# Top-token selection, relative-position attention and a spline feed-forward layer

A Trainium2 kernel in raw Bass, and a series of changes to it. Each change is traced through the code, then its result is given.

The program runs three stages one after another: `select_and_prepare` scores and orders the tokens, `attention` runs 12 heads over T = 525 kept tokens for each of 8 batches, and `spline_layers` computes the feed-forward part. In `attention` a batch has `STEPS = H * NT = 60` steps, one for each head and 128-row tile: the tensor engine writes scores into one of three 1024-column slots of the PSUM tensor `S`, VectorE takes the negated row maximum, and ScalarE writes the exponentials to `P`. The tensor engine then transposes `P` back into the same slot, ScalarE and VectorE split it into `PTH` and `PTL`, and a last group of matmuls weighs the values into `O`. A relative-position band is fetched by DMA into one half of `Z` per head. Most hand-overs in `attention` are ordered by a semaphore wrapped in `Count`, whose `at(b, k)` gives `b * per + (k + 1 + credit)`, while matmuls for projections of neighbouring batches run as jobs between the steps.

## The inputs

The reference program's inputs, by name, type and shape:

~~~text
x: float32 [8, 750, 192]
L0_tok_gamma: float32 [192]
L0_tok_beta: float32 [192]
L0_tok_w: float32 [192]
L0_tok_b: float32 [1]
L0_attn_qkv_w: float32 [576, 192]
L0_attn_qkv_b: float32 [576]
L0_attn_out_w: float32 [192, 192]
L0_attn_out_b: float32 [192]
L0_attn_rel_pos_emb: float32 [33, 16]
L0_ffn_w1: float32 [512, 192, 16]
L0_ffn_w2: float32 [192, 512, 16]
~~~

## The kernel

This version passes the check below. Parts that the changes do not touch are left out, as marked.

~~~python
import concourse.bass as bass
from concourse import mybir
from contextlib import ExitStack
F32 = mybir.dt.float32
F16 = mybir.dt.float16
BF16 = mybir.dt.bfloat16
I32 = mybir.dt.int32
U32 = mybir.dt.uint32
ALU = mybir.AluOpType
ACT = mybir.ActivationFunctionType
AX = mybir.AxisListType
B, N, D = 8, 750, 192
T = int(N * 0.7)
H, HD = 12, 16
R = 33
REL = 16
HID, CP = 512, 16
LN_EPS = 1e-5
INV_H = 13.0 / 8.0
TC = 6
TP = N // TC
NT = -(-T // 128)
TAIL = T - 128 * (NT - 1)
HALF = D // 2
NH2 = H // 2
WIN = 128 + 2 * REL
SKEW = WIN + 127
TOK = B * T
UT = 3
UN = 128 * UT
UNITS = -(-TOK // UN)
TOKP = UNITS * UN
KT1 = D * CP // 128
MC = HID // 128
WSCALE = 1024.0
class Chain:
    def __init__(self, engine, sem):
        self.engine, self.sem, self.n = engine, sem, 0
    def __call__(self, ins):
        self.n += 1
        ins.then_inc(self.sem, 1)
        self.engine.wait_ge(self.sem, self.n)
    def rewind(self):
        self.engine.sem_clear(self.sem)
        self.n = 0
def bcast(ap, n):
    return ap.unsqueeze(2).broadcast_to(list(ap.shape) + [n])
def select_and_prepare(nc, sb, pb, sem, x, gamma, beta, w, bias, w1, w2, scores_dram, sorted_dram,
                       p2_dram, ident, W1S, W2S, w1_unscale, w2_dram):
    X = sb("X", [TP, B, TC, D], F32)
    XC = sb("XC", [TP, TC, D], F32)
    SQ = sb("SQ", [TP, 2, TC, D], F32)
    PR = sb("PR", [TP, TC, D], F32)
# ... lines 54 to 69 left out
    ALLS = sb("ALLS", [TP, 2, N], F32)
# ... lines 71 to 76 left out
    ST = sb("ST", [128, 8192], F32)
# ... lines 78 to 81 left out
    PT = [pb(f"PT{i}", [128, 512], F32) for i in range(4)]
# ... lines 83 to 105 left out
    def w1_piece(m):
        return ST[:, (m % 2) * 4096:(m % 2) * 4096 + D * CP]
    def w2_piece():
        return ST[0:HALF, :]
    def turns():
        for m in range(MC):
            for f in range(KT1 // 4):
                yield m, f
        for oc in range(2):
            for f in range(MC * CP // 4):
                yield MC + oc, f
    TURNS = list(turns())
    W1F = KT1 // 4
    W2F = MC * CP // 4
    def turn_dst(piece, f, part):
        if piece < MC:
            return W1S[:, 4 * f:4 * f + 4, piece, part, :]
        return W2S[:, piece - MC, 4 * f:4 * f + 4, part, :]
    def turn_src(piece, i):
        if piece < MC:
            return PT[i % 4][:, :].rearrange("p (f n) -> p f n", f=4)
        return PT[i % 4][:, 0:4 * HALF].rearrange("p (f n) -> p f n", f=4)
    first_turn = [next(i for i, t in enumerate(TURNS) if t[0] == p) for p in range(MC + 2)]
    last_turn = [max(i for i, t in enumerate(TURNS) if t[0] == p) for p in range(MC + 2)]
    with nc.Block() as block:
        @block.sync
        def _(sp):
            def load_w1(m):
                sp.wait_ge(w_turned, last_turn[m - 2] + 1)
                sp.dma_start(w1_piece(m), w1[128 * m:128 * (m + 1), :, :].rearrange("o d k -> o (d k)"))\
                  .then_inc(w_in[m % 2], 16)
            def load_w2(oc):
                sp.wait_ge(w_turned, last_turn[MC + oc - 1] + 1)
                sp.dma_start(w2_piece(), w2[HALF * oc:HALF * (oc + 1), :, :].rearrange("o d k -> o (d k)"))\
                  .then_inc(w_in[0], 16)
            def store_w2(oc):
                sp.wait_ge(w_lo, last_turn[MC + oc] + 1)
                sp.wait_ge(w_hi, last_turn[MC + oc] + 1)
                sp.dma_start(w2_dram[oc], W2S[:, oc, :, :, :]).then_inc(p2_out, 16)
# ... lines 145 to 161 left out
            sp.dma_start(p2_dram.rearrange("(c p) -> p c", p=HALF), p2col[0:HALF, :],
                         allow_slow_non_contiguous=True).then_inc(p2_out, 16)
            store_w2(1)
            sp.wait_ge(p2_out, 48)
        @block.gpsimd
        def _(pool):
            nc.gpsimd.memset(ident[:, :], 0.0).then_inc(mask_built, 1)
            nc.gpsimd.memset(earlier[:, :, :], 1.0).then_inc(mask_built, 1)
            pool.wait_ge(mask_built, 2)
# ... lines 171 to 175 left out
            nc.gpsimd.iota(row0[:, :].rearrange("p (b c) -> p b c", c=TC), pattern=[[N, B], [0, TC]], base=0,
                           channel_multiplier=0, allow_small_or_imprecise_dtypes=True).then_inc(tie_mask, 1)
            for b in range(B):
                pool.wait_ge(place_ready, b + 1)
# ... lines 180 to 213 left out
        def _(pe):
            pe.wait_ge(ident_ready, 1)
            for i, (piece, f) in enumerate(TURNS):
# ... lines 217 to 220 left out
                for g in range(4):
# ... lines 222 to 229 left out
                    else:
                        v = w2_piece().rearrange("o (m d k) -> o m d k", m=MC, k=CP)
                        last = nc.tensor.transpose(PT[i % 4][:, HALF * g:HALF * (g + 1)],
                                                   v[:, k // CP, :, k % CP], ident[0:HALF, 0:HALF])
                last.then_inc(w_turned, 1)
        @block.vector
        def _(dve):
# ... lines 237 to 242 left out
            def squares(b):
                dve.wait_ge(squared, b + 1)
                nc.vector.tensor_reduce(s_sq[:, b * TC:(b + 1) * TC], SQ[:, b % 2, :, :], AX.X, ALU.add)\
                  .then_inc(dve_chain, 1)
                chain.n += 1
# ... lines 248 to 273 left out
            chain(nc.vector.tensor_tensor(s_dot[:, :], s_dot[:, :], s_r[:, :], ALU.mult))
            nc.vector.tensor_scalar(score[:, :], s_dot[:, :], c0[:, 0:1], None, ALU.add).then_inc(score_ready, 1)
            dve.wait_ge(score_ready, 1)
            def row_scale(piece):
# ... lines 278 to 304 left out
            def ranks(b):
# ... lines 306 to 315 left out
                chain(nc.vector.tensor_tensor(above[:, s], above[:, s], ties[:, s], ALU.add))
                nc.vector.tensor_tensor(place[:, s], above[:, s], row0[:, s], ALU.add).then_inc(place_ready, 1)
            row_scale(0)
            dve.wait_ge(tie_mask, 2)
# ... lines 320 to 331 left out
    def __init__(self, sem, per, credit=0):
        self.sem, self.per, self.credit = sem, per, credit
    def at(self, b, k):
        return b * self.per + (k + 1 + self.credit)
def attention(nc, sb, pb, sem, qkv_w, qkv_b, out_w, out_b, rel, sorted_dram, parts_dram, skew_dram, h2_dram,
              x2_dram, ident):
    STEPS = H * NT
    KB = T // 5
    NJ = T // KB
    SCALE = HD ** -0.5
    JA = NJ // 2 + 1
    PSCALE = 2.0 ** 14
    Q, KLO, KHI = range(3)
    COPIES = ((0, 0, 0, 1, 1, 2), (0, 1, 2, 0, 1, 0))
    STACK = 6 * HD
    HF0 = (T + 1) // 2
    QKS = sb("QKS", [STACK, 3, H, T], BF16)
    P = sb("P", [128, 2, T], F32)
    zero = P[:, :, :].rearrange("p a t -> p (a t)")[:, 0:NT * 127]
    PTH = sb("PTH", [KB, 3, NJ * 128], F16)
    PTL = sb("PTL", [KB, 3, NJ * 128], F16)
    DS = sb("DS", [128, H, NT, R], F32)
    V = sb("V", [KB, NJ, D], F32)
    VS = sb("VS", [KB, NJ, H, 3 * HD], BF16)
    U = sb("U", [128, 2, NT, WIN], F32)
    Z = sb("Z", [128, 2, NT, WIN], F32)
# ... lines 358 to 369 left out
    XP = sb("XP", [HALF, 3, 3, 2, T], BF16)
    wnat = sb("wnat", [HALF, 8, D], F32)
    WT = sb("WT", [HALF, 2, 3 * D], F32)
    WoT = sb("WoT", [HALF, 2, D], F32)
    ET = sb("ET", [HALF, R], F32)
    hm = sb("hm", [HALF, NH2], F32)
    EB = sb("EB", [HALF, NH2, R], F32)
# ... lines 377 to 379 left out
    ssum = sb("ssum", [128, NT], F32)
    mean = sb("mean", [128, NT], F32)
    vsum = sb("vsum", [128, NT], F32)
    var = sb("var", [128, NT], F32)
    rstd = sb("rstd", [128, NT], F32)
    nt_ = sb("nt_", [128, NT], F32)
    mhalf = sb("mhalf", [128, NT], F32)
    nmax = sb("nmax", [128, 4], F32)
    rs = sb("rs", [128, 2, NT], F32)
    rinv = sb("rinv", [128, 2, NT], F32)
    S = pb("S", [128, 3 * 1024], F32)
    O = pb("O", [128, 512], F32)
    spare = pb("spare", [128, 512], F32)
    CR = 3
    scored = Count(sem("scored"), STEPS, 1)
    maxed = Count(sem("maxed"), STEPS)
    exped = Count(sem("exped"), STEPS, CR)
    turned = Count(sem("turned"), 2 * STEPS, CR)
    hi_ready = Count(sem("hi_ready"), STEPS, CR)
    lo_ready = Count(sem("lo_ready"), STEPS, CR)
    weighed = Count(sem("weighed"), STEPS, CR)
    rec_done = Count(sem("rec_done"), H, 1)
    normed = Count(sem("normed"), 2 * H, 2)
    att_ready = Count(sem("att_ready"), 2 * H, 1)
    u_ready = Count(sem("u_ready"), H)
    u_part = Count(sem("u_part"), H)
    u_out = [Count(sem(f"u_out{i}"), 16 * H // 2) for i in range(2)]
    z_in = [Count(sem(f"z_in{i}"), 16 * H // 2) for i in range(2)]
    ht_in = Count(sem("ht_in"), 32)
    hres_ready = Count(sem("hres_ready"), 1, 1)
    values_split = Count(sem("values_split"), 2)
    job_done = sem("job_done")
    job_free = sem("job_free")
    JPRO, JBODY, JSETUP = 19, 25, 5
# ... lines 414 to 417 left out
    xn_ready = sem("xn_ready")
    split1 = Count(sem("split1"), 3)
    split2 = Count(sem("split2"), 3)
    split3 = Count(sem("split3"), 3)
    split4 = Count(sem("split4"), 3)
    keys_shifted = Count(sem("keys_shifted"), 4)
    parts_out = Count(sem("parts_out"), 16 * 3)
    stack_in = [Count(sem(f"stack_in{i}"), 16 * 18) for i in range(2)]
    rows_out = Count(sem("rows_out2"), 16 * 4, 16)
    setup_in = sem("setup_in")
    shifts_ready = sem("shifts_ready")
# ... lines 429 to 433 left out
    def settle(eng):
        eng.sem_inc(stood, 1)
    def tile_rows(i):
        return 128 if i < NT - 1 else TAIL
    V_JOBS = [("V", j) for j in range(3)]
    FIRST_JOBS = [("X", 0), ("X", 1), ("X", 2)] + [("QK", j) for j in range(8)] + [("D", i) for i in range(NT)] + \
        V_JOBS
    P_JOBS = [("X", 0), ("X", 1), ("X", 2)] + [("QK", j) for j in range(8)] + V_JOBS + \
        [("D", i) for i in range(NT)]
    E_JOBS = [("A", 0), ("A", 1), ("A", 2)] + [("O", i) for i in range(3)]
    JOB_STEP = {job: k + 1 for k, job in enumerate(E_JOBS)}
# ... lines 445 to 448 left out
    def jobs_before(b):
        return JSETUP + JPRO + b * JBODY
    def jobs_of(b, more):
        base = jobs_before(b)
        jobs = [(kind, j, base + k, b - 1) for k, (kind, j) in enumerate(E_JOBS)]
        if more:
            jobs += [(kind, j, base + 6 + k, b + 1) for k, (kind, j) in enumerate(P_JOBS)]
        return jobs
    def halves(k):
        return (0, HF0) if k == 0 else (HF0, T)
    def setup_bank(k):
        return S[:, 512 * (k % 6):512 * (k % 6 + 1)]
    def pe_job(pe, kind, j, base, b, setup=False):
        if not setup:
            PJ = spare
            pe.wait_ge(job_free, base)
        else:
            PJ = setup_bank(base)
            needs = {"W": 0, "X": 0, "QK": JSETUP + 3, "D": JSETUP + 7, "V": JSETUP + 16}[kind]
            if max(needs, base - 5) > 0:
                pe.wait_ge(job_free, max(needs, base - 5))
            if (kind, j) == ("D", 0):
                pe.wait_ge(shifts_ready, 1)
        if kind in "XA" and j == 2:
            settle(pe)
        if kind == "W":
            if j < 4:
                c, lo, hi = j // 2, 4 * (j % 2), 4 if j % 2 == 0 else 6
                for g in range(lo, hi):
                    last = nc.tensor.transpose(PJ[0:HALF, (g - lo) * HALF:(g - lo + 1) * HALF],
                                               wnat[:, g, c * HALF:(c + 1) * HALF], ident[0:HALF, 0:HALF])
            else:
                for g in range(4):
                    c, o = g // 2, g % 2
                    last = nc.tensor.transpose(PJ[0:HALF, g * HALF:(g + 1) * HALF],
                                               wnat[:, 6 + o, c * HALF:(c + 1) * HALF], ident[0:HALF, 0:HALF])
        elif kind in "XA":
            src = xn if kind == "X" else attn
            if kind == "X" and j == 0:
                pe.wait_ge(xn_ready, norm_no(b, 0))
            if j < 2:
                for i in range(NT - 1):
                    last = nc.tensor.transpose(PJ[0:HALF, i * 128:(i + 1) * 128],
                                               src[:, i, j * HALF:(j + 1) * HALF], ident[:, :])
            else:
                for c in range(2):
                    last = nc.tensor.transpose(PJ[0:HALF, c * TAIL:(c + 1) * TAIL],
                                               src[0:TAIL, NT - 1, c * HALF:(c + 1) * HALF],
                                               ident[0:TAIL, 0:TAIL])
        elif kind == "QK":
            oc, (lo, hi) = j // 2, halves(j % 2)
            for c in range(2):
                last = nc.tensor.matmul(PJ[0:HALF, 0:hi - lo], WT[:, c, oc * HALF:(oc + 1) * HALF],
                                        xT[:, c, lo:hi], start=(c == 0), stop=(c == 1))
        elif kind == "D":
            m = tile_rows(j)
            for c in range(2):
                last = nc.tensor.matmul(PJ[0:m, c * NH2 * R:(c + 1) * NH2 * R], qf[:, c, 128 * j:128 * j + m],
                                        EB[:, :, :].rearrange("p h r -> p (h r)"), start=True, stop=True)
        elif kind == "V":
            for g in range(2 * j, min(2 * j + 2, NJ)):
                for c in range(2):
                    last = nc.tensor.matmul(PJ[0:KB, (g % 2) * D:(g % 2 + 1) * D], xT[:, c, KB * g:KB * (g + 1)],
                                            WT[:, c, 2 * D:3 * D], start=(c == 0), stop=(c == 1))
        else:
            for i in range(2 * j, min(2 * j + 2, NT)):
                m = tile_rows(i)
                for c in range(2):
                    last = nc.tensor.matmul(PJ[0:m, (i % 2) * D:(i % 2 + 1) * D], aT[:, c, 128 * i:128 * i + m],
                                            WoT[:, c, :], start=(c == 0), stop=(c == 1))
        last.then_inc(job_done, 1)
    def pe_score(pe, b, n):
        h, i = divmod(n, NT)
        m, t0 = tile_rows(i), 128 * i
        w0, w1 = max(0, t0 - REL), min(T, t0 + 128 + REL)
        if n == 0 or n == NH2 * NT:
            s = stack_in[h // NH2]
            pe.wait_ge(s.sem, s.at(b, 16 * 18 - 1))
        if i == 0:
            pe.wait_ge(z_in[h % 2].sem, z_in[h % 2].at(b, 16 * (h // 2) + 15))
        pe.wait_ge(lo_ready.sem, lo_ready.at(b, n - 3))
        base = (n % 3) * 1024
        q = QKS[:, Q, h, t0:t0 + m]
        cuts = [(lo, hi) for lo, hi in ((0, min(w1, 512)), (512, w1)) if lo < hi]
        for lo, hi in cuts:
            nc.tensor.matmul(S[0:m, base + lo:base + hi], q, QKS[:, KLO, h, lo:hi], start=True, stop=False)
            z0 = max(lo, w0)
            last = nc.tensor.matmul(S[0:m, base + z0:base + hi], ident[0:m, 0:m],
                                    Z[0:m, h % 2, i, z0 - t0 + REL:hi - t0 + REL], start=False, stop=True)
        for lo, hi in ((w1, 512), (512, T)):
            if lo >= w1 and lo < hi:
                last = nc.tensor.matmul(S[0:m, base + lo:base + hi], q, QKS[:, KHI, h, lo:hi],
                                        start=True, stop=True)
        last.then_inc(scored.sem, 1)
    def pe_turn(pe, b, n):
        m = tile_rows(n % NT)
        pe.wait_ge(exped.sem, exped.at(b, n))
        if m < 128:
            settle(pe)
        for j in range(NJ):
            col = (n % 3) * 1024 + 512 + 128 * (j - JA)
            last = nc.tensor.transpose(S[0:KB, col:col + m],
                                       P[0:m, n % 2, KB * j:KB * (j + 1)], ident[0:m, 0:m])
            if j in (JA - 1, NJ - 1):
                last.then_inc(turned.sem, 1)
    def pe_weigh(pe, b, n):
        h, i = divmod(n, NT)
        m = tile_rows(i)
        if i == 0:
            pe.wait_ge(normed.sem, normed.at(b, 2 * h - 1))
        if i == 0 and h % NH2 == 0:
            pe.wait_ge(values_split.sem, values_split.at(b, h // NH2))
        pe.wait_ge(lo_ready.sem, lo_ready.at(b, n))
        o = i * 3 * HD
        for j in range(NJ):
            nc.tensor.matmul(O[0:m, o:o + 3 * HD], PTH[:, n % 3, 128 * j:128 * j + m], VS[:, j, h, :],
                             start=(j == 0), stop=False)
            last = nc.tensor.matmul(O[0:m, o:o + 2 * HD], PTL[:, n % 3, 128 * j:128 * j + m],
                                    VS[:, j, h, 0:2 * HD], start=False, stop=(j == NJ - 1))
        last.then_inc(weighed.sem, 1)
    def read_job(eng, kind, j, base, b, setup=False):
        PJ = setup_bank(base) if setup else spare
        eng.wait_ge(job_done, base + 1)
        if kind == "W":
            if j < 4:
                c, lo, hi = j // 2, 4 * (j % 2), 4 if j % 2 == 0 else 6
                ins = nc.scalar.activation(WT[:, c, lo * HALF:hi * HALF], PJ[0:HALF, 0:(hi - lo) * HALF], ACT.Copy)
            else:
                ins = nc.scalar.activation(WoT[:, :, :].rearrange("p c n -> p (c n)"), PJ[0:HALF, 0:4 * HALF],
# ... lines 578 to 608 left out
    def norm_no(b, which):
        if which == 0:
            return 2 * b + 1
        return 2 * B + 1 if isinstance(b, int) and b == B - 1 else 2 * b + 4
# ... lines 613 to 620 left out
    def norm_square(act, b, which):
        act.wait_ge(centred, norm_no(b, which))
        nc.scalar.activation(xn[:, :, :], xc[:, :, :], ACT.Square).then_inc(squared, 1)
    def norm_sum(dve, b, which):
        dve.wait_ge(squared, norm_no(b, which))
        nc.vector.tensor_reduce(vsum[:, :], xn[:, :, :], AX.X, ALU.add).then_inc(vsummed, 1)
    def norm_root(pool, chain, b, which):
        pool.wait_ge(vsummed, norm_no(b, which))
# ... lines 629 to 635 left out
    def norm_scale(dve, b, which):
        dve.wait_ge(vsummed, norm_no(b, which))
        dve.wait_ge(rstd_ready, norm_no(b, which))
        nc.vector.tensor_tensor(xn[:, :, :], xc[:, :, :], bcast(rstd[:, :], D), ALU.mult)\
          .then_inc(xn_ready, 1)
    def whole(t):
        return t[:, :, :].rearrange("p c t -> p (c t)")
    SRC = (qf, kl, kf)
    REST = (qr, kl, kf)
    def part(s, k):
        return XP[:, s, k, :, :].rearrange("p c t -> p (c t)")
    def split_a(act, b, s, base):
        if s == Q:
            act.wait_ge(job_free, base + 3 + 4)
        else:
            act.wait_ge(keys_shifted.sem, keys_shifted.at(b, 1 if s == KLO else 3))
        if s == Q:
            act.wait_ge(parts_out.sem, b * 48)
        nc.scalar.activation(part(s, 0), whole(SRC[s]), ACT.Copy).then_inc(split1.sem, 1)
    def split_b(dve, b, s):
        dve.wait_ge(split1.sem, split1.at(b, s))
        nc.vector.tensor_tensor(whole(REST[s]), whole(SRC[s]), part(s, 0), ALU.subtract).then_inc(split2.sem, 1)
    def split_c(act, b, s):
        act.wait_ge(split2.sem, split2.at(b, s))
        nc.scalar.activation(part(s, 1), whole(REST[s]), ACT.Copy).then_inc(split3.sem, 1)
    def split_d(dve, b, s):
        dve.wait_ge(split3.sem, split3.at(b, s))
        nc.vector.tensor_tensor(part(s, 2), whole(REST[s]), part(s, 1), ALU.subtract).then_inc(split4.sem, 1)
    def act_exp(act, b, n):
        h, i = divmod(n, NT)
        m = tile_rows(i)
        act.wait_ge(maxed.sem, maxed.at(b, n))
        act.wait_ge(turned.sem, turned.at(b, 2 * n - 3))
        if i == 0:
            act.wait_ge(rec_done.sem, rec_done.at(b, max(0, h - 1) - 1))
        nc.scalar.activation(P[0:m, n % 2, :], S[0:m, (n % 3) * 1024:(n % 3) * 1024 + T], ACT.Exp,
                             bias=nmax[0:m, n % 4:n % 4 + 1], accum_out=rs[0:m, h % 2, i:i + 1])\
          .then_inc(exped.sem, 1)
    def turned_tile(t, n, m, j0, j1):
        lo = (n % 3) * 1024 + 512 + 128 * (j0 - JA) if t is S else (n % 3) * NJ * 128 + 128 * j0
        flat = t[0:KB, :] if t is S else t[:, :, :].rearrange("p s t -> p (s t)")
        cut = flat[:, lo:lo + (j1 - j0) * 128]
        return cut if m == 128 else cut.rearrange("p (j t) -> p j t", t=128)[:, :, 0:m]
    def split_high(act, b, n):
        m = tile_rows(n % NT)
        act.wait_ge(weighed.sem, weighed.at(b, n - 3))
        for k, (j0, j1) in enumerate(((0, JA), (JA, NJ))):
# ... lines 683 to 686 left out
    def split_low(dve, b, n):
        m = tile_rows(n % NT)
        dve.wait_ge(hi_ready.sem, hi_ready.at(b, n))
        nc.vector.scalar_tensor_tensor(turned_tile(PTL, n, m, 0, NJ), turned_tile(S, n, m, 0, NJ), PSCALE,
                                       turned_tile(PTH, n, m, 0, NJ), ALU.mult, ALU.subtract)\
          .then_inc(lo_ready.sem, 1)
    def split_values(dve, chain, b, half, k):
        v = V[:, :, half * HALF:(half + 1) * HALF].rearrange("p j (h d) -> p j h d", d=HD)
        vs = [VS[:, :, half * NH2:(half + 1) * NH2, q * HD:(q + 1) * HD] for q in range(3)]
        if k == 0:
            if not (isinstance(b, int) and b == 0):
                dve.wait_ge(weighed.sem, weighed.at(b - 1, (half + 1) * NH2 * NT - 1))
            chain(nc.vector.tensor_copy(vs[0], v))
        elif k == 1:
            chain(nc.vector.tensor_tensor(v, v, vs[0], ALU.subtract))
        elif k == 2:
            chain(nc.vector.tensor_copy(vs[1], v))
        else:
            nc.vector.tensor_tensor(vs[2], v, vs[1], ALU.subtract).then_inc(values_split.sem, 1)
    def dve_max(dve, b, n):
        m = tile_rows(n % NT)
        dve.wait_ge(scored.sem, scored.at(b, n))
        nc.vector.tensor_reduce(nmax[0:m, n % 4:n % 4 + 1], S[0:m, (n % 3) * 1024:(n % 3) * 1024 + T], AX.X,
                                ALU.max, negate=True).then_inc(maxed.sem, 1)
    def dve_norm(dve, b, h):
        dve.wait_ge(exped.sem, exped.at(b, h * NT + NT - 1))
        nc.vector.reciprocal(rinv[:, h % 2, :], rs[:, h % 2, :]).then_inc(rec_done.sem, 1)
        dve.wait_ge(rec_done.sem, rec_done.at(b, h))
        dve.wait_ge(weighed.sem, weighed.at(b, h * NT + NT - 1))
        parts = O[:, 0:NT * 3 * HD].rearrange("p (i k d) -> p i d k", k=3, d=HD)
        nf = NT - 1
        for rows, i0, i1 in ((128, 0, nf), (TAIL, nf, NT)):
            nc.vector.tensor_reduce(attn[0:rows, i0:i1, h * HD:(h + 1) * HD], parts[0:rows, i0:i1, :, :], AX.X, ALU.add)\
              .then_inc(normed.sem, 1)
        dve.wait_ge(normed.sem, normed.at(b, 2 * h + 1))
        for rows, i0, i1 in ((128, 0, nf), (TAIL, nf, NT)):
            nc.vector.scalar_tensor_tensor(attn[0:rows, i0:i1, h * HD:(h + 1) * HD], attn[0:rows, i0:i1, h * HD:(h + 1) * HD],
                                           1.0 / PSCALE, bcast(rinv[0:rows, h % 2, i0:i1], HD), ALU.mult,
                                           ALU.mult).then_inc(att_ready.sem, 1)
# ... lines 726 to 730 left out
        nc.gpsimd.tensor_copy(U[:, h % 2, :, 0:R], DS[:, h, :, :]).then_inc(u_part.sem, 1)
        nc.gpsimd.tensor_copy(U[:, h % 2, :, R:WIN], DS[:, h, :, R - 1:R].broadcast_to([128, NT, WIN - R]))\
          .then_inc(u_ready.sem, 1)
    def store_rows(sp, b, h):
        sp.wait_ge(u_part.sem, u_part.at(b, h))
        sp.wait_ge(u_ready.sem, u_ready.at(b, h))
        settle(sp)
        z = z_in[h % 2]
        sp.wait_ge(z.sem, z.at(b, 16 * (h // 2) - 1))
        sp.dma_start(skew_dram[h % 2, :, :, 127:SKEW], U[:, h % 2, :, :]).then_inc(u_out[h % 2].sem, 16)
    def load_band(sp, b, h):
        u = u_out[h % 2]
        sp.wait_ge(u.sem, u.at(b, 16 * (h // 2) + 15))
        settle(sp)
        if not (isinstance(b, int) and b * STEPS + (h - 1) * NT <= 0):
            sp.wait_ge(scored.sem, scored.at(b, (h - 1) * NT - 1))
        rows = skew_dram[h % 2]
        src = bass.AP(tensor=rows.tensor, offset=rows.offset + 127,
                      ap=[[NT * SKEW - 1, 128], [SKEW, NT], [1, WIN]])
        sp.dma_start(Z[:, h % 2, :, :], src).then_inc(z_in[h % 2].sem, 16)
    def row0_of(b):
        return b * N
    def load_tokens(sp, b):
        rows = sorted_dram[bass.ds(b * N, T), :] if not isinstance(b, int) else sorted_dram[b * N:b * N + T, :]
        sp.dma_start(ht[:, 0:NT - 1, :], rows[0:128 * (NT - 1), :].rearrange("(i p) d -> p i d", p=128))\
          .then_inc(ht_in.sem, 16)
        sp.dma_start(ht[0:TAIL, NT - 1, :], rows[128 * (NT - 1):T, :]).then_inc(ht_in.sem, 16)
    def store_parts(sp, b):
        for c in range(2):
            sp.wait_ge(stack_in[c].sem, b * 16 * 18)
        for s in range(3):
            sp.wait_ge(split4.sem, split4.at(b, s))
            sp.dma_start(parts_dram[s].rearrange("k c p t -> p k c t"), XP[:, s, :, :, :]).then_inc(parts_out.sem, 16)
    def load_stack(sp, b, c):
        for s in range(3):
            for g, k in enumerate(COPIES[0 if s == Q else 1]):
                sp.dma_start(QKS[g * HD:(g + 1) * HD, s, c * NH2:(c + 1) * NH2, :],
                             parts_dram[s, k, c].rearrange("(h d) t -> d h t", d=HD)).then_inc(stack_in[c].sem, 16)
    def store_results(sp, b):
# ... lines 770 to 776 left out
    def residual(pool, b):
        pool.wait_ge(ht_in.sem, ht_in.at(b, 31))
        pool.wait_ge(job_free, jobs_before(b) + 6)
        settle(pool)
        nc.gpsimd.tensor_tensor(hres[:, :, :], ht[:, :, :], bo[:, :].unsqueeze(1).broadcast_to([128, NT, D]),
                                ALU.add).then_inc(hres_ready.sem, 1)
    def shift_keys(pool, b, base, high):
        if high:
# ... lines 785 to 792 left out
    def loop_batches(eng, turn, chain=None):
        with eng.Fori(0, B - 1) as b:
            turn(b, True)
            if chain:
                chain.rewind()
        turn(B - 1, False)
    with nc.Block() as block:
        @block.sync
        def _(sp):
            sp.dma_start(wnat[:, 0:6, :], qkv_w.rearrange("(j p) d -> p j d", p=HALF)).then_inc(setup_in, 16)
            sp.dma_start(wnat[:, 6:8, :], out_w.rearrange("(j p) d -> p j d", p=HALF)).then_inc(setup_in, 16)
            sp.dma_start(bqk[:, :], qkv_b[0:4 * HALF].rearrange("(j p) -> p j", p=HALF),
                         allow_slow_non_contiguous=True).then_inc(setup_in, 16)
            sp.dma_start(bv[:, :], qkv_b[2 * D:3 * D].partition_broadcast(128)).then_inc(setup_in, 16)
            sp.dma_start(bo[:, :], out_b.partition_broadcast(128)).then_inc(setup_in, 16)
            for h in range(NH2):
                sp.dma_start(ET[h * HD:(h + 1) * HD, :], rel.rearrange("r d -> d r"),
                             allow_slow_non_contiguous=True).then_inc(setup_in, 16)
            sp.sem_inc(rows_out.sem, 16)
            sp.wait_ge(zeros_ready, 2)
# ... lines 813 to 828 left out
            def turn(b, more):
# ... lines 830 to 840 left out
                if more:
                    store_parts(sp, b + 1)
                    sp.wait_ge(parts_out.sem, parts_out.at(b + 1, 47))
                    sp.wait_ge(scored.sem, scored.at(b, NH2 * NT - 1))
                    load_stack(sp, b + 1, 0)
                if more:
                    store_rows(sp, b + 1, 0)
                    store_rows(sp, b + 1, 1)
                    load_band(sp, b + 1, 0)
                    sp.wait_ge(scored.sem, scored.at(b, STEPS - 1))
                    load_stack(sp, b + 1, 1)
                    load_band(sp, b + 1, 1)
# ... lines 853 to 902 left out
        def _(act):
# ... lines 904 to 920 left out
            def turn(b, more):
                for n in range(STEPS + 1):
                    if n >= 1:
                        split_high(act, b, n - 1)
                    if n < STEPS:
                        act_exp(act, b, n)
                    for kind, k, base, of in jobs_of(b, more):
# ... lines 928 to 931 left out
                    if more:
                        if n == 16:
                            norm_square(act, b + 1, 0)
                        for f, s, at in ((split_a, Q, 29), (split_c, Q, 33), (split_a, KLO, 42), (split_a, KHI, 43),
                                         (split_c, KLO, 46), (split_c, KHI, 47)):
                            if n == at:
                                f(act, b + 1, s, *([jobs_before(b) + 6] if f is split_a else []))
# ... lines 939 to 942 left out
            loop_batches(act, turn)
        @block.tensor
        def _(pe):
            pe.sem_inc(scored.sem, 1)
            pe.sem_inc(turned.sem, CR)
            pe.sem_inc(weighed.sem, CR)
            pe.wait_ge(setup_in, 16 * 11)
            pe.wait_ge(tables, 5)
            for j in range(JSETUP):
                pe_job(pe, "W", j, j, 0, True)
            for k, (kind, j) in enumerate(FIRST_JOBS):
                pe_job(pe, kind, j, JSETUP + k, 0, True)
            pe.wait_ge(job_free, JSETUP + JPRO)
            def turn(b, more):
                for n in range(STEPS + 2):
                    if n < STEPS:
                        pe_score(pe, b, n)
                    if 1 <= n <= STEPS:
                        pe_turn(pe, b, n - 1)
                    for kind, k, base, of in jobs_of(b, more):
                        if JOB_STEP[kind, k] == n:
                            if (kind, k) == ("A", 0):
                                pe.wait_ge(att_ready.sem, att_ready.at(b - 1, 2 * H - 1))
                            if (kind, k) == ("D", 0):
                                pe.wait_ge(u_ready.sem, u_ready.at(b, H - 1))
                            pe_job(pe, kind, k, base, of)
                    if n >= 2:
                        pe_weigh(pe, b, n - 2)
                if not more:
                    pe.wait_ge(att_ready.sem, att_ready.at(b, 2 * H - 1))
                    for k, (kind, j) in enumerate(E_JOBS):
                        pe_job(pe, kind, j, jobs_before(b) + 6 + k, b)
            loop_batches(pe, turn)
        @block.vector
        def _(dve):
            chain = Chain(dve, dve_chain)
            dve.sem_inc(lo_ready.sem, CR)
            dve.sem_inc(rec_done.sem, 1)
            dve.sem_inc(normed.sem, 2)
            dve.sem_inc(att_ready.sem, 1)
            dve.wait_ge(tables, 5)
            dve.wait_ge(zeros_ready, 2)
            dve.wait_ge(setup_in, 16 * 11)
            norm_centre(dve, chain, 0, 0)
            norm_sum(dve, 0, 0)
            norm_scale(dve, 0, 0)
            split_b(dve, 0, Q)
            for k, (kind, j) in enumerate(V_JOBS):
                read_job(dve, kind, j, JSETUP + 16 + k, 0, True)
            split_d(dve, 0, Q)
            split_b(dve, 0, KLO)
            split_b(dve, 0, KHI)
            split_d(dve, 0, KLO)
            split_d(dve, 0, KHI)
            dve.wait_ge(job_free, JSETUP + 19)
# ... lines 998 to 1000 left out
            def turn(b, more):
                for n in range(STEPS + 2):
                    if n < STEPS:
                        dve_max(dve, b, n)
                    if 1 <= n <= STEPS:
                        split_low(dve, b, n - 1)
                    if n in (4, 6, 8, 11):
# ... lines 1008 to 1052 left out
def spline_layers(nc, sb, pb, sem, h2_dram, x2_dram, w2_dram, p2_dram, W1S, w1_unscale, ident, out):
    FN = 4 * UN
    ROUND4 = 1.5 * 2.0 ** 25
    A, BB = "A", "B"
    CH = [A, BB, 0, 1, 2, 3]
    W2S = sb("W2S3", [128, 2, MC * CP, 2, HALF], F16)
    E = sb("E", [128, 2, 2, CP, UN], F16)
    TT = sb("TT", [128, 4, UN], F32)
    P2 = sb("P2", [128, 4, UN], F32)
    QQ = sb("QQ", [128, 4, UN], F32)
    Q2 = sb("Q2", [128, 4, UN], F32)
    C16 = sb("C16", [128, 2, 4, UN], F16)
    SH = sb("SH", [128, 2, 4, UN], F16)
    SL = sb("SL", [128, 2, 4, UN], F16)
    Y = sb("Y", [128, UN], F32)
# ... lines 1068 to 1080 left out
    PX = pb("PX", [128, 512], F32)
# ... lines 1082 to 1108 left out
    def groups(ch):
        return 2 if ch == BB else 4
    def slot(ch):
        return {A: 0, BB: 1}[ch] if isinstance(ch, str) else ch % 2
    def settle(eng):
        eng.sem_inc(stood, 1)
    def pe_x(pe, u, part):
# ... lines 1116 to 1122 left out
        for i in range(UT):
            src = x2l[:, i, 0:128] if part == 0 else xb[:, i, :, :].rearrange("p d a -> p (d a)")
            last = nc.tensor.transpose(PX[:, i * 128:(i + 1) * 128], src, ident[:, :])
        last.then_inc(xt_done, 1)
    def pe_l1(pe, u, ch):
        if ch == A and not (isinstance(u, int) and u == 0):
            pe.wait_ge(hid_ready, MC * u)
        e = slot(ch)
        for g in range(groups(ch)):
            pe.wait_ge(basis_ready, group0(u, ch) + g + 1)
            for r in range(4):
                k = 4 * g + r
                kt = k if ch == A else CP + k
                for m in range(MC):
# ... lines 1137 to 1140 left out
                    last = nc.tensor.matmul(o, W1S[:, kt, m, 1, :], E[:, e, 0, k, :], start=False, stop=last_k)
            last.then_inc(group_used, 1)
        if ch == BB:
            pe.wait_ge(group_used, group0(u, ch) + groups(ch))
            pe.sem_inc(l1_done, 1)
    def pe_l2(pe, u, m):
        if m == 0 and not (isinstance(u, int) and u == 1):
            pe.wait_ge(sum_ready, u - 1)
        for g in range(4):
            pe.wait_ge(basis_ready, group0(u, m) + g + 1)
            for r in range(4):
                k = 4 * g + r
                for i in range(UT):
# ... lines 1154 to 1159 left out
                    last = nc.tensor.matmul(L2[:, o + D:o + 2 * D], E[:, m % 2, 1, k, t], W2S[:, :, m * CP + k, 0, :],
                                            start=False, stop=last_k)
            last.then_inc(group_used, 1)
        if m == MC - 1:
            pe.wait_ge(group_used, group0(u, m) + 4)
# ... lines 1165 to 1175 left out
    def clamp(dve, u, ch):
# ... lines 1177 to 1179 left out
        else:
            dve.wait_ge(hid_ready, MC * (u - 1) + ch + 1)
            src = hid[:, ch, :]
        nc.vector.tensor_scalar(Y[:, :], src, 8.0, -8.0, ALU.min, ALU.max).then_inc(y_ready, 1)
    def front_1(dve, u, ch):
        n = no(u, ch)
        dve.wait_ge(t_ready, n + 1)
        nc.vector.tensor_scalar(C16[:, slot(ch), :, :], TT[:, :, :], ROUND4, -ROUND4, ALU.add, ALU.add)\
          .then_inc(c_ready, 1)
        dve.wait_ge(c_ready, n + 1)
        nc.vector.tensor_tensor(TT[:, :, :], TT[:, :, :], C16[:, slot(ch), :, :], ALU.subtract).then_inc(d_ready, 1)
    def front_2(dve, u, ch):
        dve.wait_ge(a_ready, no(u, ch) + 1)
        nc.vector.tensor_scalar(QQ[:, :, :], TT[:, :, :], 1.0, -1.0, ALU.min, ALU.add).then_inc(q_ready, 1)
    def front_3(dve, u, ch):
        dve.wait_ge(sq_ready, no(u, ch) + 1)
        nc.vector.scalar_tensor_tensor(P2[:, :, :], TT[:, :, :], 2.0, P2[:, :, :], ALU.subtract, ALU.mult)\
          .then_inc(p3_ready, 1)
    def front_4(dve, u, ch):
        n = no(u, ch)
        dve.wait_ge(p3_ready, n + 1)
        dve.wait_ge(q3_ready, n + 1)
        nc.vector.tensor_tensor(Q2[:, :, :], Q2[:, :, :], P2[:, :, :], ALU.subtract).then_inc(b_ready, 1)
    def mask(dve, u, ch, g):
        s = slot(ch)
        to = gB[:, g:g + 1] if ch == BB else 4.0 * g
        nc.vector.tensor_scalar(E[:, s, 1, 4 * g:4 * g + 4, :], C16[:, s, :, :], to, None, ALU.is_equal).then_inc(masked, 1)
# ... lines 1207 to 1232 left out
    def hidden(dve, u):
        dve.wait_ge(l1_done, u + 1)
        for m in range(MC):
            nc.vector.tensor_scalar(hid[:, m, :], L1[m][:, 0:UN], w1_unscale[:, m:m + 1], None, ALU.mult)\
              .then_inc(hid_ready, 1)
    def sums(dve, u):
        dve.wait_ge(low_ready, u + 1)
        nc.vector.tensor_tensor(low[:, :, :], l2v[:, :, 0:D], low[:, :, :], ALU.add).then_inc(sum_ready, 1)
    def dve_round(dve, front, back):
        if front:
# ... lines 1243 to 1281 left out
    def act_x(act, u, part):
        act.wait_ge(xt_done, 2 * u + part + 1)
        if not (isinstance(u, int) and u == 0):
            act.wait_ge(y_ready, no(u - 1, A if part == 0 else BB) + 1 if not isinstance(u, int) or u > 1
                        else part + 1)
        nc.scalar.activation(xt[:, part, :], PX[:, 0:UN], ACT.Copy).then_inc(xt_ready, 1)
    def act_low(act, u):
        act.wait_ge(l2_done, u + 1)
        if not (isinstance(u, int) and u == 0):
            act.wait_ge(stored, 16 * 3 * u)
        nc.scalar.activation(low[:, :, :], l2v[:, :, D:2 * D], ACT.Copy).then_inc(low_ready, 1)
# ... lines 1293 to 1301 left out
    def pool_x(pool, u):
        pool.wait_ge(x_in, 16 * (u + 1))
        if not (isinstance(u, int) and u == 0):
            pool.wait_ge(xt_done, 2 * u)
        settle(pool)
        nc.gpsimd.tensor_copy(xb[:, :, :, :], x2l[:, :, 128:D].unsqueeze(3).broadcast_to([128, UT, 64, 2]))\
          .then_inc(xb_ready, 1)
    def pool_out(pool, u):
# ... lines 1310 to 1315 left out
        settle(pool)
        nc.gpsimd.tensor_tensor(low[:, :, :], low[:, :, :], h2l[:, :, :], ALU.add).then_inc(out_ready, 1)
    def rows_of(dram, u):
        rows = dram[bass.ds(u * UN, UN), :] if not isinstance(u, int) else dram[u * UN:(u + 1) * UN, :]
        return rows.rearrange("(i p) d -> p i d", p=128)
    def sp_x(sp, u):
        if not (isinstance(u, int) and u == 0):
            sp.wait_ge(xb_ready, u)
            settle(sp)
            sp.wait_ge(xt_done, 2 * u)
        sp.dma_start(x2l[:, :, :], rows_of(x2_dram, u)).then_inc(x_in, 16)
    def sp_h(sp, u):
        if not (isinstance(u, int) and u == 0):
            sp.wait_ge(out_ready, u)
        sp.dma_start(h2l[:, :, :], rows_of(h2_dram, u)).then_inc(h_in, 16)
# ... lines 1331 to 1338 left out
    def loop_units(eng, turn):
        turn(1)
        with eng.Fori(2, UNITS - 1) as u:
            turn(u)
        turn(UNITS - 1)
    def last_turn(u):
        return isinstance(u, int) and u == UNITS - 1
    def first_turn(u):
        return isinstance(u, int) and u == 1
    with nc.Block() as block:
# ... lines 1349 to 1356 left out
            def turn(u):
                if not last_turn(u):
                    sp_x(sp, u + 1)
                if not first_turn(u):
                    sp_out(sp, u - 2)
                    sp_h(sp, u - 1)
# ... lines 1363 to 1368 left out
        def _(pool):
# ... lines 1370 to 1372 left out
            nc.gpsimd.iota(gB[:, :], pattern=[[4, 2]], base=0, channel_multiplier=8,
                           allow_small_or_imprecise_dtypes=True).then_inc(const3, 1)
            pool.wait_ge(p2_in, 16)
            pool_x(pool, 0)
# ... lines 1377 to 1473 left out
def program(nc, x, gamma, beta, w, bias, qkv_w, qkv_b, out_w, out_b, rel, w1, w2, out):
    scores_dram = nc.dram_tensor("scores_dram", (B, N), F32).ap()
    sorted_dram = nc.dram_tensor("sorted_dram", (B * N, D), F32).ap()
    w2_dram = nc.dram_tensor("w2_dram", (2, 128, MC * CP, 2, HALF), F16).ap()
    parts_dram = nc.dram_tensor("parts_dram", (3, 3, 2, HALF, T), BF16).ap()
    skew_dram = nc.dram_tensor("skew_dram", (2, 128, NT, SKEW), F32).ap()
    h2_dram = nc.dram_tensor("h2_dram", (T + TOKP, D), F32).ap()
    x2_dram = nc.dram_tensor("x2_dram", (T + TOKP, D), F32).ap()
    p2_dram = nc.dram_tensor("p2_dram", (D,), F32).ap()
    with ExitStack() as whole:
        def keep(name, shape, dt):
            return whole.enter_context(nc.sbuf_tensor(name, shape, dt))
# ... lines 1486 to 1488 left out
        with ExitStack() as ctx:
            sb = lambda name, shape, dt: ctx.enter_context(nc.sbuf_tensor(name, shape, dt))
            pb = lambda name, shape, dt: ctx.enter_context(nc.psum_tensor(name, shape, dt))
            sem = lambda name: ctx.enter_context(nc.semaphore(name))
# ... lines 1493 to 1495 left out
        with ExitStack() as ctx:
            sb = lambda name, shape, dt: ctx.enter_context(nc.sbuf_tensor(name, shape, dt))
            pb = lambda name, shape, dt: ctx.enter_context(nc.psum_tensor(name, shape, dt))
            sem = lambda name: ctx.enter_context(nc.semaphore(name))
            attention(nc, sb, pb, sem, qkv_w, qkv_b, out_w, out_b, rel, sorted_dram, parts_dram, skew_dram,
                      h2_dram, x2_dram, ident)
        with ExitStack() as ctx:
            sb = lambda name, shape, dt: ctx.enter_context(nc.sbuf_tensor(name, shape, dt))
            pb = lambda name, shape, dt: ctx.enter_context(nc.psum_tensor(name, shape, dt))
            sem = lambda name: ctx.enter_context(nc.semaphore(name))
            spline_layers(nc, sb, pb, sem, h2_dram[T:, :], x2_dram[T:, :], w2_dram, p2_dram, W1S, w1_unscale, ident, out)
_INS = ['x', 'L0_tok_gamma', 'L0_tok_beta', 'L0_tok_w', 'L0_tok_b', 'L0_attn_qkv_w', 'L0_attn_qkv_b',
        'L0_attn_out_w', 'L0_attn_out_b', 'L0_attn_rel_pos_emb', 'L0_ffn_w1', 'L0_ffn_w2']
_OUTS = [((B, T, D), 'float32')]
def kernel(**inputs):
# ... lines 1511 to 1516 left out
    for name in _INS:
        a = _np.ascontiguousarray(inputs[name])
        arrays[f"in_{name}_dram"] = a
        args.append(nc.dram_tensor(f"in_{name}_dram", a.shape, _mybir.dt.from_np(a.dtype), kind="ExternalInput").ap())
    for i, (shape, dtype) in enumerate(_OUTS):
        dt = _mybir.dt.from_np(_np.dtype(dtype))
        args.append(nc.dram_tensor(f"out_{i}_dram", shape, dt, kind="ExternalOutput").ap())
# ... lines 1524 to 1528 left out
~~~

## The check

Each version is built for the chip and then run in the instruction-level simulator with its race detector on. The run must end, and the outputs must be finite and agree with the reference within bounds. A version can fail by a data race (a PSUM bank conflict among them), a semaphore race, a deadlock, NaN or inf, wrong values, a read of memory that it has not written, or a refusal by the build. The simulator fills memory that was never written with NaN and refuses most reads of bytes that still belong to an earlier tile.

## Change 1, to the kernel above

This one passes the check and is taken as given; some later changes start from it.

~~~diff
--- before.py
+++ after.py
@@ -392,6 +392,7 @@
     spare = pb("spare", [128, 512], F32)
     CR = 3
     scored = Count(sem("scored"), STEPS, 1)
+    banded = Count(sem("banded"), STEPS, 1)
     maxed = Count(sem("maxed"), STEPS)
     exped = Count(sem("exped"), STEPS, CR)
     turned = Count(sem("turned"), 2 * STEPS, CR)
@@ -520,7 +521,7 @@
     def pe_score(pe, b, n):
         h, i = divmod(n, NT)
         m, t0 = tile_rows(i), 128 * i
-        w0, w1 = max(0, t0 - REL), min(T, t0 + 128 + REL)
+        w1 = min(T, t0 + 128 + REL)
         if n == 0 or n == NH2 * NT:
             s = stack_in[h // NH2]
             pe.wait_ge(s.sem, s.at(b, 16 * 18 - 1))
@@ -531,10 +532,7 @@
         q = QKS[:, Q, h, t0:t0 + m]
         cuts = [(lo, hi) for lo, hi in ((0, min(w1, 512)), (512, w1)) if lo < hi]
         for lo, hi in cuts:
-            nc.tensor.matmul(S[0:m, base + lo:base + hi], q, QKS[:, KLO, h, lo:hi], start=True, stop=False)
-            z0 = max(lo, w0)
-            last = nc.tensor.matmul(S[0:m, base + z0:base + hi], ident[0:m, 0:m],
-                                    Z[0:m, h % 2, i, z0 - t0 + REL:hi - t0 + REL], start=False, stop=True)
+            last = nc.tensor.matmul(S[0:m, base + lo:base + hi], q, QKS[:, KLO, h, lo:hi], start=True, stop=True)
         for lo, hi in ((w1, 512), (512, T)):
             if lo >= w1 and lo < hi:
                 last = nc.tensor.matmul(S[0:m, base + lo:base + hi], q, QKS[:, KHI, h, lo:hi],
@@ -704,8 +702,15 @@
         else:
             nc.vector.tensor_tensor(vs[2], v, vs[1], ALU.subtract).then_inc(values_split.sem, 1)
     def dve_max(dve, b, n):
-        m = tile_rows(n % NT)
+        h, i = divmod(n, NT)
+        m, t0, base = tile_rows(i), 128 * i, (n % 3) * 1024
+        w0, w1 = max(0, t0 - REL), min(T, t0 + 128 + REL)
+        if i == 0:
+            dve.wait_ge(z_in[h % 2].sem, z_in[h % 2].at(b, 16 * (h // 2) + 15))
         dve.wait_ge(scored.sem, scored.at(b, n))
+        nc.vector.tensor_tensor(S[0:m, base + w0:base + w1], S[0:m, base + w0:base + w1],
+                                Z[0:m, h % 2, i, w0 - t0 + REL:w1 - t0 + REL], ALU.add).then_inc(banded.sem, 1)
+        dve.wait_ge(banded.sem, banded.at(b, n))
         nc.vector.tensor_reduce(nmax[0:m, n % 4:n % 4 + 1], S[0:m, (n % 3) * 1024:(n % 3) * 1024 + T], AX.X,
                                 ALU.max, negate=True).then_inc(maxed.sem, 1)
     def dve_norm(dve, b, h):
@@ -743,7 +748,7 @@
         sp.wait_ge(u.sem, u.at(b, 16 * (h // 2) + 15))
         settle(sp)
         if not (isinstance(b, int) and b * STEPS + (h - 1) * NT <= 0):
-            sp.wait_ge(scored.sem, scored.at(b, (h - 1) * NT - 1))
+            sp.wait_ge(banded.sem, banded.at(b, (h - 1) * NT - 1))
         rows = skew_dram[h % 2]
         src = bass.AP(tensor=rows.tensor, offset=rows.offset + 127,
                       ap=[[NT * SKEW - 1, 128], [SKEW, NT], [1, WIN]])
@@ -957,8 +962,6 @@
                 for n in range(STEPS + 2):
                     if n < STEPS:
                         pe_score(pe, b, n)
-                    if 1 <= n <= STEPS:
-                        pe_turn(pe, b, n - 1)
                     for kind, k, base, of in jobs_of(b, more):
                         if JOB_STEP[kind, k] == n:
                             if (kind, k) == ("A", 0):
@@ -966,6 +969,8 @@
                             if (kind, k) == ("D", 0):
                                 pe.wait_ge(u_ready.sem, u_ready.at(b, H - 1))
                             pe_job(pe, kind, k, base, of)
+                    if 1 <= n <= STEPS:
+                        pe_turn(pe, b, n - 1)
                     if n >= 2:
                         pe_weigh(pe, b, n - 2)
                 if not more:
@@ -978,6 +983,7 @@
             chain = Chain(dve, dve_chain)
             dve.sem_inc(lo_ready.sem, CR)
             dve.sem_inc(rec_done.sem, 1)
+            dve.sem_inc(banded.sem, 1)
             dve.sem_inc(normed.sem, 2)
             dve.sem_inc(att_ready.sem, 1)
             dve.wait_ge(tables, 5)
~~~

## Change 2, to the kernel above

~~~diff
--- before.py
+++ after.py
@@ -966,6 +966,8 @@
                             if (kind, k) == ("D", 0):
                                 pe.wait_ge(u_ready.sem, u_ready.at(b, H - 1))
                             pe_job(pe, kind, k, base, of)
+                    if 1 <= n <= STEPS:
+                        pe_turn(pe, b, n - 1)
                     if n >= 2:
                         pe_weigh(pe, b, n - 2)
                 if not more:
~~~

The change adds a call of pe_turn for step n - 1 after the job loop in the tensor turn, and leaves the earlier call in place. Two things are to be checked: whether turned rises by exactly the 2 * STEPS per batch that its Count assumes, and whether every transpose into S is complete before split_high and split_low read those columns.

`pe_turn` increments `turned` at `j in (JA - 1, NJ - 1)`, that is j = 2 and j = 4, so two per call. The semaphore starts at `CR` = 3, and `Count(sem("turned"), 2 * STEPS, CR)` gives step 0 of batch 0 the values 4 and 5, and step 1 the values 6 and 7. With two calls per step `turned` rises by 4, so 240 per batch instead of 120. The first call for step 0 already brings it to 5; the second brings it to 7 before any transpose of step 1 is issued.

The second call writes the same columns, `(n % 3) * 1024 + 512 + 128 * (j - JA)`: for step 0, columns 128 to 511 in the slot's first bank and 512 to 767 in its second. Its only wait is `exped.at(b, n)`, which the first call has already passed. `split_high` on ScalarE reads columns 128 to 511 once step 0's count is there, and nothing orders that read against the repeated j = 0 to 2 transposes.

The Trainium skill's PSUM page makes two engines on one bank and quadrant at the same time an error. The early counts for step 1 are a second fault, met later because step 0 comes first.

Verdict: it fails with a data race.

Result: the version failed with a data race.

~~~text
PsumBankConflict: PSUM bank conflict (core 0): Activation READ(S) and the earlier PE WRITE(S) both use PSUM bank 0, partitions 0-31, and nothing orders them: the earlier instruction is PE instruction #306 and engine Activation is only synchronized with PE instructions through #297. Two engines may not access one 2048-byte PSUM bank within the same 32-partition quadrant at the same time, reads included and whether or not their bytes overlap (here partitions 0-104 on PE and 0-104 on Activation): the bank is one single-ported RAM per partition and the hardware does not arbitrate. On trn2 the NEFF runs to completion and NRT reports TRAINIUM_NC_ERROR_TYPE_PSUM_COLLISION (NRT_EXEC_COMPLETED_WITH_ERR, code 1004), a colliding read can return corrupted data and a colliding Activation or DVE write is mostly dropped; measured for every pairing of a PE write, an Activation read or write and a DVE read or write in one block, clean across quadrants and across banks. Order the two with a semaphore wait, or put them on different banks. (neuron-cc's scheduler fences such pairs, in a pass concourse does not run; Tile serializes the accesses to each PSUM bank.)
[cut]
~~~

## Change 3, on top of change 1

~~~diff
--- before.py
+++ after.py
@@ -525,8 +525,6 @@
         if n == 0 or n == NH2 * NT:
             s = stack_in[h // NH2]
             pe.wait_ge(s.sem, s.at(b, 16 * 18 - 1))
-        if i == 0:
-            pe.wait_ge(z_in[h % 2].sem, z_in[h % 2].at(b, 16 * (h // 2) + 15))
         pe.wait_ge(lo_ready.sem, lo_ready.at(b, n - 3))
         base = (n % 3) * 1024
         q = QKS[:, Q, h, t0:t0 + m]
@@ -748,7 +746,7 @@
         sp.wait_ge(u.sem, u.at(b, 16 * (h // 2) + 15))
         settle(sp)
         if not (isinstance(b, int) and b * STEPS + (h - 1) * NT <= 0):
-            sp.wait_ge(banded.sem, banded.at(b, (h - 1) * NT - 1))
+            sp.wait_ge(scored.sem, scored.at(b, (h - 1) * NT - 1))
         rows = skew_dram[h % 2]
         src = bass.AP(tensor=rows.tensor, offset=rows.offset + 127,
                       ap=[[NT * SKEW - 1, 128], [SKEW, NT], [1, WIN]])
~~~

The change removes the z_in wait from pe_score and makes load_band wait on scored instead of banded. Two things are to be checked: whether dve_max has finished reading a half of Z when the scored count lets load_band overwrite it, and whether every instruction that reads Z still follows a z_in wait on its own engine.

`load_band` for head h refills `Z[:, h % 2, :, :]`, the half that head h - 2 used. For h = 2 in batch 0 the wait is now `scored.at(b, 4)`, reached when `pe_score` finishes step 4, the last tile of head 0. `pe_score` no longer reads `Z`; the reader is the `tensor_tensor` in `dve_max`, which itself waits for `scored` and increments `banded` afterwards.

`pe_score` of step 4 waits for `lo_ready.at(b, 1)`, from `split_low` of step 1; `pe_turn` of step 2, ahead of it on the tensor queue, waits for `exped` of step 2, which follows `dve_max` of step 2. In the VectorE turn that `split_low` stands behind `dve_max` of step 2 and ahead of `dve_max` of steps 3 and 4. So `scored` can reach the awaited count with the adds for tiles 3 and 4 of head 0 still to read half 0. The `u_out` wait in `load_band` concerns `skew_dram` and does not cover them. The DMA can overwrite the band under those reads.

The second place is in order: `pe_score` takes `q` and `QKS` only, and `dve_max` waits on `z_in` at `i == 0` before its add. That wait orders a load before its reads; the reads before the next load are left unordered.

Verdict: it fails with a data race.

Result: the version failed with a data race.

~~~text
RaceCondition: Single-core race (core 0)
WRITE(Z) without proper synchronization with prior op READ(Z) which is DVE instruction #291, but this WRITE is only synchronized with DVE instructions through #290. The current op is SDMA packets on HWDGE queue of SP (qSPDynamicHW) engines 0,1,2,3,4,5,6,7,8,9,10,11,12,13,14,15 (#86 on engine 0).
Prior Instruction I-6704 : DVE TensorTensor wait:S[scored]>=R[DVE_tmp_6699] out=[dt.float32@S_set+368:[[3072, 128], [1, 157]]] in=[dt.float32@S_set+368:[[3072, 128], [1, 157]], dt.float32@Z_set+480:[[1600, 128], [1, 157]]] op=AluOpType.add  update:S[banded]++1
[cut]
~~~

## Change 4, on top of change 1

~~~diff
--- before.py
+++ after.py
@@ -525,8 +525,6 @@
         if n == 0 or n == NH2 * NT:
             s = stack_in[h // NH2]
             pe.wait_ge(s.sem, s.at(b, 16 * 18 - 1))
-        if i == 0:
-            pe.wait_ge(z_in[h % 2].sem, z_in[h % 2].at(b, 16 * (h // 2) + 15))
         pe.wait_ge(lo_ready.sem, lo_ready.at(b, n - 3))
         base = (n % 3) * 1024
         q = QKS[:, Q, h, t0:t0 + m]
~~~

The change removes from pe_score the z_in wait at the first tile of each head. Two things are to be checked: whether the z_in wait in dve_max covers every remaining read of Z, and whether the lo_ready and stack_in waits alone keep pe_score from overwriting S slots in use or reading QKS before it is loaded.

In the version it starts from, the matmuls in `pe_score` take `q` and `QKS`, and `Z` is read by the `tensor_tensor` in `dve_max`. At `i == 0` that function waits for `z_in[h % 2].at(b, 16 * (h // 2) + 15)`, which is 96b + 16(h // 2) + 16: all 16 increments of load number h // 2 + 1 of the batch. The next load into that half waits for `banded` of the head's last tile, so no later load can fill this count, and tiles 1 to 4 follow on the same queue. Every read of `Z` is covered.

`lo_ready.at(b, n - 3)` is 60b + n + 1 against three credits, so step 3 is the first to wait for a `split_low`, that of step 0. The add, the maximum, `act_exp`, `pe_turn` and `split_high` of the slot precede that `split_low` through `banded`, `maxed`, `exped`, `turned` and `hi_ready`. Slots are two whole banks, so neighbouring steps share none.

`stack_in` still demands 18 × 16 = 288 per batch at n = 0 and n = 30, before each half of `QKS` is used. `z_in` counted `Z` loads only, so neither guard loses anything.

Verdict: it passes the check.

Result: the version passed the check.
